# A change to a kernel

A Trainium2 kernel in raw Bass for eight cores. Each change is traced through the code before it is run; then its result is given, and at the end why.

## The inputs

From the reference program:

~~~python
kernel_name = 'mk_prb_d1_jaxref_2048_6a91f2'
def setup_inputs(seed: int = 0):
    np.random.seed(seed)
    _w = jnp.asarray
    def _L0_attn_setup():
        import jax, jax.numpy as jnp
        import numpy as np
        DIM = 2048
        N_HEADS = 32
        N_KV_HEADS = 8
        ROPE_THETA = 10000.0
        def _rope(x, theta):
            B, N, H, D = x.shape
            freq = theta ** (-(jnp.arange(D // 2, dtype=jnp.float32) * (2.0 / D)))
            phase = jnp.arange(N, dtype=jnp.float32)[:, None] * freq[None, :]
            c = jnp.cos(phase)[None, :, None, :]
            s = jnp.sin(phase)[None, :, None, :]
            x0, x1 = (x[..., 0::2], x[..., 1::2])
            return jnp.stack([x0 * c - x1 * s, x0 * s + x1 * c], axis=-1).reshape(B, N, H, D)
        key = jax.random.key(seed)
        k0, k1, k2, k3, k4 = jax.random.split(key, 5)
        B, N = (2, 1024)
        kv_dim = DIM // (N_HEADS // N_KV_HEADS)
        return {'x': jax.random.normal(k0, (B, N, DIM), jnp.float32), 'wq': jax.random.normal(k1, (DIM, DIM), jnp.float32) * 0.02, 'wk': jax.random.normal(k2, (DIM, kv_dim), jnp.float32) * 0.02, 'wv': jax.random.normal(k3, (DIM, kv_dim), jnp.float32) * 0.02, 'wo': jax.random.normal(k4, (DIM, DIM), jnp.float32) * 0.02}
    _L0_attn_in = _L0_attn_setup()
    def _L0_ffn_setup():
        import jax, jax.numpy as jnp
        import numpy as np
        EPS = 1e-05
        def _quant_weight(w):
            scale = jnp.mean(jnp.abs(w)) + EPS
            wq = jnp.clip(jnp.round(w / scale), -1.0, 1.0)
            return (wq, scale)
        def _quant_act(x):
            s = jnp.max(jnp.abs(x), axis=-1, keepdims=True) / 127.0 + EPS
            xq = jnp.clip(jnp.round(x / s), -128.0, 127.0)
            return (xq, s)
        def _qlinear(x, w):
            wq, ws = _quant_weight(w)
            xq, xs = _quant_act(x)
            y = jnp.einsum('bsi,oi->bso', xq, wq)
            return y * xs * ws
        key = jax.random.key(seed)
        k1, k2, k3, k4 = jax.random.split(key, 4)
        H, I = (2048, 8192)
        x = jax.random.normal(k1, (4, 4096, H), dtype=jnp.float32)
        w_gate = jax.random.normal(k2, (I, H), dtype=jnp.float32) * (1.0 / np.sqrt(H))
        w_up = jax.random.normal(k3, (I, H), dtype=jnp.float32) * (1.0 / np.sqrt(H))
        w_down = jax.random.normal(k4, (H, I), dtype=jnp.float32) * (1.0 / np.sqrt(I))
        return {'x': x, 'w_gate': w_gate, 'w_up': w_up, 'w_down': w_down}
    _L0_ffn_in = _L0_ffn_setup()
    _d = {
        "L0_attn_x": _L0_attn_in["x"],
        "L0_attn_wq": _L0_attn_in["wq"],
        "L0_attn_wk": _L0_attn_in["wk"],
        "L0_attn_wv": _L0_attn_in["wv"],
        "L0_attn_wo": _L0_attn_in["wo"],
        "L0_ffn_w_gate": _L0_ffn_in["w_gate"],
        "L0_ffn_w_up": _L0_ffn_in["w_up"],
        "L0_ffn_w_down": _L0_ffn_in["w_down"],
    }
    _x0 = _d["L0_attn_x"]
    _d["L0_attn_x"] = jax.random.normal(jax.random.fold_in(jax.random.key(seed), 1), (8, 2048, 2048), dtype=_x0.dtype)
    del _x0
    return _d
~~~

## The kernel

This version passes the check below. Parts that the changes do not touch are left out, as marked.

~~~python
import numpy as np
import ml_dtypes
import concourse.bass as bass
import concourse.mybir as mybir
from concourse.bass_utils import run_bass_kernel_spmd
F32 = mybir.dt.float32
BF16 = mybir.dt.bfloat16
F16 = mybir.dt.float16
F8 = mybir.dt.float8e4
AF = mybir.ActivationFunctionType
ALU = mybir.AluOpType
AXX = mybir.AxisListType.X
T = 2048
D = 2048
KV = 512
I = 8192
NH = 32
NKV = 8
NT = 16
NP = 4
NU = NT * NP
DC = 16
ICN = 64
MAGIC = float(np.float32(1.5 * 2.0 ** 23))
NEG = -1.0e30
WN = float(2048 * 8192)
_NC_CACHE = {}
def n_max(u):
    return u // NP + 1
# ... lines 30 to 43 stand in the diff
    if t < 0:
        return 2
    u, s = BLK[t]
    nx = n_max(u + 1) if u + 1 < NU else 0
    return min(ST0[min(u + 3, NU)], ST0[u + 1] + -(-(s + 1) * nx // n_max(u)) + 3, NB)
def weighted_count(t):
    if t < 0:
        return 0
    u, s = BLK[t]
    return max(ST0[u] + s - 1 - (1 if s == 2 else 0), 0)
def maxima_of(t):
    return BLK[max_count(t - 1):max_count(t)]
def weighted_of(t):
    return BLK[weighted_count(t - 1):weighted_count(t)]
def last_maxima(t):
    return [v for v, s in maxima_of(t) if s == n_max(v) - 1] if t >= 0 else []
def last_weighted(t):
    return [v for v, s in weighted_of(t) if s == n_max(v) - 1] if t >= 0 else []
def shift_of(t):
    return [v for back in (1, 2) for v in last_maxima(t - back) if min(t - back + 2, ST0[v] - 1) == t]
def key_flip(u):
    i, p = u // NP, u % NP
    return i + 1 < NT and p == (1 if i <= 1 else 2)
def ring_uses():
# ... lines 68 to 86 left out
    for t, (u, s) in enumerate(BLK):
        i, p = u // NP, u % NP
# ... lines 89 to 91 left out
        if s == 0 and u + 3 < NU:
            use("q", u + 3)
        if s == side_step(u) and i + 1 < NT:
# ... lines 95 to 104 left out
        if s == n_max(u) - 1:
            if key_flip(u):
                use("kt", i + 1)
            if u + 3 < NU:
# ... lines 109 to 112 left out
def rope_uses():
    r = {("k", 0): 0, ("q", 0): 1, ("q", 1): 2, ("q", 2): 3}
    for u in range(NU):
        if u + 3 < NU:
            r["q", u + 3] = len(r)
        if u % NP == 1 and u // NP + 1 < NT:
            r["k", u // NP + 1] = len(r)
# ... lines 120 to 123 left out
NS = 64
SWEEPS = ("a1", "b", "a6", "c5", "a7", "c3", "a4")
WFORM = {"a1": 0, "b": 2, "a6": 5, "c5": 4, "a7": 6, "c3": 1, "a4": 3}
XFORM = {"a1": 3, "b": 4, "a6": 1, "c5": 0, "a7": 2, "c3": 5, "a4": 6}
HSWEEPS = ("a1", "d4", "b", "a6", "c5", "a7", "c3")
HFORM = {"d4": 3, "a1": 0, "b": 2, "a6": 5, "c5": 4, "a7": 6, "c3": 7}
DFORM = {"d4": 1, "a1": 0, "b": 2, "a6": 5, "c5": 4, "a7": 6, "c3": 3}
NA = 16
def down_jobs(st):
    return range(-(-max(st - NA - 1, 0) * NS // (NS - NA - 1)), -(-max(st - NA, 0) * NS // (NS - NA - 1)))
def by_scalar(n):
    return n < 32 and n % 5 in (1, 3)
def scalar_rounded(n):
    return sum(by_scalar(m) for m in range(min(n, 31) + 1))
def vector_rounded(n):
    return n + 1 - scalar_rounded(n)
def pieces():
    at = {}
    for st in range(NS):
        if st + 1 < NS:
# ... lines 144 to 151 stand in the diff
    return at
PIECE = pieces()
def build_nc():
    nc = bass.Bass("TRN2", target_bir_lowering=False)
    x_d = nc.dram_tensor("x", [T, D], F32, kind="ExternalInput")
    wq_d = nc.dram_tensor("wq", [D, D], F32, kind="ExternalInput")
    wk_d = nc.dram_tensor("wk", [D, KV], F32, kind="ExternalInput")
    wv_d = nc.dram_tensor("wv", [D, KV], F32, kind="ExternalInput")
    wo_d = nc.dram_tensor("wo", [D, D], F32, kind="ExternalInput")
    wg_d = nc.dram_tensor("wgT", [D, I], F32, kind="ExternalInput")
    wu_d = nc.dram_tensor("wuT", [D, I], F32, kind="ExternalInput")
    wd_d = nc.dram_tensor("wdT", [I, D], F32, kind="ExternalInput")
    cs_d = nc.dram_tensor("cs", [128, NT * 96], F32, kind="ExternalInput")
    mask_d = nc.dram_tensor("mask", [128, 128], BF16, kind="ExternalInput")
    pm_d = nc.dram_tensor("maskT", [128, 128], BF16, kind="ExternalInput")
    bm_d = nc.dram_tensor("maskrow", [128, 512], BF16, kind="ExternalInput")
    id_d = nc.dram_tensor("ident", [128, 128], BF16, kind="ExternalInput")
    idf_d = nc.dram_tensor("identf", [128, 128], F32, kind="ExternalInput")
    y_d = nc.dram_tensor("y", [T, D], F32, kind="ExternalOutput")
    xqT_d = nc.dram_tensor("xqT_s", [128, DC * T], F16, kind="Internal")
# ... lines 172 to 176 left out
    sx_d = nc.dram_tensor("sx_s", [1, T], F32, kind="Internal")
    f_d = nc.dram_tensor("f_s", [1, T], F32, kind="Internal")
    A = nc.alloc_sbuf_tensor
    arena = A("arena", [128, 104192], BF16)
    def at(off, n, dt):
        ap = arena[:, off // 2:off // 2 + n * 4 // 2 if dt == F32 else off // 2 + (n if dt != F8 else n // 2)]
        return ap if dt == BF16 else ap.bitcast(dt)
    wbig = at(0, 32 * 1024, BF16)
    xbuf = at(161792, 2 * D, F32)
    f32a = at(178176, 2 * D, F32)
    csb = at(194560, 2048, BF16)
    atb = at(198656, 2048, BF16)
    stg0 = at(202752, 1024, F32)
    wrow = at(206848, 256, F32)[0:1, :]
    xform = tuple(at(k, 8 * 1024, F16) for k in (145408, 14336, 161792, 65536, 81920, 98304, 114688))
    rmgt = at(30720, 3 * 2 * 1024, F32)
    rm = rmgt[:, 0:2048]
    gt = tuple(rmgt[:, 2048 + 1024 * k:3072 + 1024 * k] for k in (0, 1, 3, 2))
    wslot = tuple(at(k, 7 * 1024, F16) for k in (131072, 0))
    sxb = at(55296, T, F32)
# ... lines 197 to 203 stand in the diff
    wdb = tuple(at(131072 + 8192 * k, 16 * 512, F8) for k in range(3))
    hst = tuple(at(155648 + 4096 * k, 1024, F32) for k in range(5))
    cp = tuple(at(176128 + 4096 * k, 1024, F32) for k in range(4))
    yt = tuple(at(192512 + 2048 * k, 512, F32) for k in range(4))
    fb = at(200704, 1024, F32)
    wq = at(0, 16 * 2048, BF16)
    wk = at(65536, 16 * 512, BF16)
    wv = at(81920, 16 * 512, BF16)
    kt = at(98304, 4 * 2048, BF16)
    vv = at(114688, 16 * 512, BF16)
    xs = at(131072, D, F32)
    xnb = at(139264, D, BF16)
    xqb = at(143360, D, BF16)
    xnT = (at(147456, D, BF16), at(151552, D, BF16))
    xqT = at(155648, D, F16)
    qf = (at(159744, 512, F32), at(161792, 512, F32))
    rot = at(163840, 512, F32)
    qb = (at(165888, 512, BF16), at(166912, 512, BF16))
    qT = (at(167936, 512, BF16), at(168960, 512, BF16), at(169984, 512, BF16), at(193792, 512, BF16))
    pT = tuple(at(171008 + 2048 * k, 1024, BF16) for k in range(4))
# ... lines 224 to 227 left out
    wpg = at(185344, 1024, F32)
    wpu = at(189440, 1024, F32)
# ... lines 230 to 250 left out
    wsums = A("wsums", [128, 384], F32)
    wred = A("wred", [128, 3], F32)
    wsum3 = A("wsum3", [128, 3], F32)
    wscl = A("wscl", [128, 3], F32)
    wsinv = A("wsinv", [128, 3], F32)
    sxwu = A("sxwu", [128, NT], F32)
    rowt = A("rowt", [16, 128], F32)
    hm, sh_all, shinv, fq, shwd = (wsums[:, k * NT:(k + 1) * NT] for k in range(5))
    nmagv = A("nmagv", [128, 1], F32)
    zerov = A("zerov", [128, 1], F32)
    magv = A("magv", [128, 1], F32)
    P = nc.alloc_psum_tensor
    pair = [P("pair%d" % k, [128, 1024], F32) for k in range(4)]
    pO, pL = pair[3][:, 0:512], pair[3][:, 512:1024]
    pA, pB = pair[0][:, 0:512], pair[0][:, 512:1024]
    pH = pair[3]
    S = nc.alloc_semaphore
    v_const, d_const, d_cs = S("v_const"), S("d_const"), S("d_cs")
    d_wk, d_wv, d_wq = S("d_wk"), S("d_wv"), [S("d_wq%d" % p) for p in range(NP)]
    full = [S("full%d" % k) for k in range(3)]
    free = [S("free%d" % k) for k in range(3)]
    d_x, v_var, s_rstd, v_negmr, s_xn = S("d_x"), S("v_var"), S("s_rstd"), S("v_negmr"), S("s_xn")
    v_sx, p_xnb, s_xr, v_xq, d_xqT = S("v_sx"), S("p_xnb"), S("s_xr"), S("v_xq"), S("d_xqT")
# ... lines 274 to 280 stand in the diff
    d_wo = [S("d_wo%d" % k) for k in range(4)]
    d_a = [S("d_a0"), S("d_a1")]
    d_x2 = [S("d_x20"), S("d_x21")]
    t_o, v_o, d_y1 = S("t_o"), S("v_o"), [S("d_y10"), S("d_y11")]
    d_raw = [S("d_raw%d" % k) for k in range(4)]
    v_xf = S("v_xf")
    d_g0, s_g0 = S("d_g0"), S("s_g0")
    d_st, s_pc, v_wj, v_wd, d_wdq = [S("d_st%d" % k) for k in range(3)], S("s_pc"), S("v_wj"), S("v_wd"), S("d_wdq")
    v_wf, t_p, s_cp, v_rd = S("v_wf"), S("t_p"), S("s_cp"), S("v_rd")
    v_gm, p_gm, s_sg, v_h, v_rm = S("v_gm"), S("p_gm"), S("s_sg"), S("v_h"), S("v_rm")
    d_h = [S("d_h%d" % k) for k in range(4)]
    t_rm, v_hm, v_f, t_fT, v_fT, d_fT = S("t_rm"), S("v_hm"), S("v_f"), S("t_fT"), S("v_fT"), S("d_fT")
    d_fb, d_hs, v_hs, v_hf = [S("d_fb0"), S("d_fb1")], [S("d_hs%d" % k) for k in range(5)], S("v_hs"), [S("v_hf%d" % k) for k in range(4)]
    v_hm0, s_hs, p_hm = S("v_hm0"), S("s_hs"), S("p_hm")
    d_wb, t_wb, t_ds, s_dc, v_dr = [S("d_wb%d" % k) for k in range(3)], S("t_wb"), S("t_ds"), S("s_dc"), S("v_dr")
    d_yl, v_y, d_y = [S("d_yl%d" % k) for k in range(4)], S("v_y"), [S("d_yo%d" % k) for k in range(4)]
    oab = (csb, atb)
    qbank = (pair[1][:, 0:512], pair[1][:, 512:1024])
    def pre_src(wt, k):
        return wt.ap().rearrange("(c p) o -> p c o", p=128)[:, k // 8, (k % 8) * 1024:(k % 8) * 1024 + 1024]
    def pre_down(k):
        return wd_d.ap().rearrange("(c p) o -> p c o", p=128)[:, k // 2, (k % 2) * 1024:(k % 2) * 1024 + 1024]
    def w_src(q, k):
        return (wg_d, wu_d)[q % 2].ap().rearrange("(c p) o -> p c o", p=128)[
# ... lines 305 to 333 left out
    def pe(t):
# ... lines 335 to 356 left out
        def queries(u):
            project(("q", u), u // NP, wq, 2048, (u % NP) * 512)
# ... lines 359 to 361 left out
        def causal(key, rows):
            for eo in range(2):
                t.matmul(bank(key, eo), identb[:], rows.unsqueeze(1).broadcast_to([128, 4, 128]), start=True, stop=False)
        def max_scores(u, s):
            i, p = u // NP, u % NP
# ... lines 367 to 385 left out
        def shift_rows(u):
# ... lines 387 to 389 left out
            t.matmul(bank(key), msh[u % 2], identb[:].unsqueeze(1).broadcast_to([128, 4, 128]),
                     start=True, stop=True).then_inc(filled(key))
        def scores(u, s):
            p, j = u % NP, key_block(u, s)
# ... lines 394 to 405 left out
        def weighted(u, s):
            p, j, n = u % NP, key_block(u, s), n_max(u)
# ... lines 408 to 445 left out
        for st, (u, s) in enumerate(BLK):
            i, p, n = u // NP, u % NP, n_max(u)
# ... lines 448 to 450 left out
            for v, b in weighted_of(st):
                if b == 0:
                    wait_read(t, ("v", v // NP))
                weighted(v, b)
            for v, b in maxima_of(st):
                if b == 0:
                    wait_read(t, ("qt", v))
                if b == v // NP:
                    wait_read(t, ("kt", b))
                max_scores(v, b)
            if s == 0 and u + 3 < NU:
# ... lines 462 to 467 left out
            if s == side_step(u) and i + 1 < NT:
# ... lines 469 to 476 left out
            if s == n - 1:
                if key_flip(u):
                    rot_flip(("kt", i + 1), ("k", i + 1))
                if u + 3 < NU:
# ... lines 481 to 485 left out
        t.wait_ge(v_ao, NU)
# ... lines 487 to 504 left out
        for st in range(NS):
            q = st
            A = pair[st % 2]
# ... lines 508 to 510 left out
            def sweep(name, dst, first):
# ... lines 512 to 517 left out
                ins.then_inc(t_p)
# ... lines 519 to 552 left out
            if st == NA:
                t.wait_ge(d_drow, 16)
                t.wait_ge(v_h, 4 * (NA // 2))
# ... lines 556 to 558 left out
            if st == NA:
                t.wait_ge(v_dscl, 1)
        t.wait_ge(v_rd, 3 * NS)
        t.wait_ge(v_h, 2 * NS)
        t.wait_ge(v_rm, NS)
# ... lines 564 to 569 left out
        t.wait_ge(v_fT, 1)
# ... lines 571 to 611 left out
    def dve(v):
# ... lines 613 to 630 left out
        def x_scale(i):
            v.wait_ge(s_xn, i + 1)
            v.reduce_max(xmax[:], xs, axis=AXX, apply_absolute_value=True)
# ... lines 634 to 662 left out
        def max_block(u, s):
            i = u // NP
            key = ("max", u, s)
            wait_full(v, key)
            if s < 4 * (i // 4):
                v.tensor_reduce(mx4[:, :, s % 4, s // 4], both(key).rearrange("p (e t) -> p e t", e=2),
                                AXX, ALU.max).then_inc(read(key))
# ... lines 670 to 672 left out
            v.tensor_reduce(mx3[:, :, slot], blk, AXX, ALU.max).then_inc(read(key))
        def shift_parts(u):
            i = u // NP
# ... lines 676 to 678 left out
            v.tensor_reduce(mfin[:], mx3[:, :, 0:i // 4 + i % 4 + 1], AXX, ALU.max)
# ... lines 680 to 692 left out
        def absum(k):
            v.wait_ge(d_pu, 16 * (k + 1))
            v.reduce_sum(wsums[:, 128 + k:129 + k], wpu, axis=AXX, apply_absolute_value=True).then_inc(v_abs)
# ... lines 696 to 710 left out
        xq_evict(0)
        x_stats(1)
        x_rstd(1)
        x_scale(1)
        x_quant(1)
        k_evict(0)
        q_evict(0)
        q_evict(1)
        q_evict(2)
        for w in range(2):
            max_block(w, 0)
            shift_parts(w)
            shift_evict(w)
        for st, (u, s) in enumerate(BLK):
            i, p, n = u // NP, u % NP, n_max(u)
            for w in last_weighted(st - 1):
                out_scale(w)
            for w, b in maxima_of(st):
                max_block(w, b)
                if b == n_max(w) - 1:
# ... lines 731 to 737 stand in the diff
                    x_evict(i + 1)
                if p == 2:
                    xq_evict(i + 1)
            if s == n - 1:
                if p == 1 and i + 2 < NT:
                    x_rstd(i + 2)
                if p == 2 and i + 2 < NT:
                    x_scale(i + 2)
                if p == 3 and i + 2 < NT:
                    x_quant(i + 2)
                if key_flip(u):
                    k_evict(i + 1)
                if u + 3 < NU:
                    q_evict(u + 3)
            for w in shift_of(st):
                shift_evict(w)
        for w in last_weighted(NB - 1):
            out_scale(w)
        out_scale(NU - 1)
        v.wait_ge(s_abs, 128)
        v.drain()
        for w in range(2):
            v.reduce_sum(wred[:, w:w + 1], wsums[:, w * 128:(w + 1) * 128], axis=AXX)
        v.drain().then_inc(v_wred)
        def shares(q, k):
            lo = wf(q, 2 * k)
            v.wait_ge(s_g0, 2 * k + 2) if q == 0 else v.wait_ge(s_pc, PIECE["w", q, 2 * k + 1] + 1)
# ... lines 765 to 775 left out
        for i in range(NT):
# ... lines 777 to 794 left out
            if i == 3:
                v.wait_ge(t_wsum, 1)
                pHv = pH[:, 0:256].rearrange("p (k t) -> p k t", t=2)
                for w in range(2):
                    v.reduce_sum(wsum3[:, w:w + 1], pHv[:, :, w], axis=AXX)
                v.drain()
                v.tensor_scalar(wscl[:, 0:2], wsum3[:, 0:2], 1.0 / WN, epsv[:], ALU.mult, ALU.add)
                v.drain()
                v.reciprocal(wsinv[:, 0:2], wscl[:, 0:2])
                v.tensor_scalar(sxwu[:], sx_all[:], wscl[:, 1:2], None, ALU.mult).then_inc(v_wscl)
                v.wait_ge(t_sxT, 1)
                v.tensor_copy(rowt[:], pair[2][0:16, 0:128]).then_inc(v_sxT)
            if i == 12:
                combine(0)
        for k in range(4):
            v.wait_ge(d_raw[k], 16)
        v.wait_ge(t_o, 4 * NT)
        v.drain()
        v.tensor_tensor(t2, b22, t1, ALU.subtract).then_inc(v_xf)
        v.tensor_tensor(t3, b22, b12, ALU.subtract).then_inc(v_xf)
        v.drain()
# ... lines 816 to 824 stand in the diff
            v.tensor_tensor(gt[k], src, gt[k], ALU.mult).then_inc(v_h)
        def running_max(b):
            v.drain()
            two = rmgt[:, 2048:6144].rearrange("p (k b t) -> p b t k", k=2, b=2)[:, b]
            half = rm[:, b * 1024:(b + 1) * 1024]
            v.reduce_max(ut[1], two, axis=AXX, apply_absolute_value=True)
            v.drain()
            v.tensor_tensor(half, ut[1], half, ALU.max).then_inc(v_rm)
        def corner(st, k, b, psum, cnt, order):
            n = st // 2
            dst = gt[k] if st % 2 == 0 else ut[k]
            v.wait_ge(t_p, 7 * st + cnt)
            v.wait_ge(s_cp, 3 * st + (1, 2, 3)[k])
            if st % 2 == 0 and n:
                v.wait_ge(d_h[k], 16 * n)
            v.tensor_tensor(dst, psum[:], ut[k], ALU.add).then_inc(v_rd)
            if st % 2:
                hidden(n, k, b, ut[k], order)
                if k == 1:
                    running_max(1)
        def last_corner(st):
            n = st // 2
            A = pair[st % 2]
            v.wait_ge(t_p, 7 * st + 7)
# ... lines 849 to 853 left out
                v.wait_ge(s_sg, 4 * n + 4)
                v.tensor_tensor(gt[3], A[:], gt[3], ALU.mult).then_inc(v_h)
                running_max(0)
        def down_share(j):
            v.wait_ge(s_pc, PIECE["d", j, 1] + 1)
            if j:
                v.wait_ge(d_wdq, 32 * j)
            v.tensor_scalar(wdf[0], wtmp, 1.0, -1.0, ALU.min, ALU.max, saturate=False).then_inc(v_wj)
            v.drain()
            v.tensor_tensor(df(4), df(1), df(0), ALU.subtract, saturate=False)
            v.tensor_tensor(df(6), df(3), df(1), ALU.subtract, saturate=False)
            v.drain()
            v.tensor_tensor(df(5), df(3), df(4), ALU.subtract, saturate=False)
            v.drain()
            v.tensor_tensor(df(1), df(2), df(5), ALU.subtract, saturate=False).then_inc(v_wd)
        for st in range(NS):
            A, B, C = pair[st % 2], pair[2], pair[3]
            if st:
                last_corner(st - 1)
# ... lines 873 to 882 stand in the diff
                shares(st + 1, 0)
                shares(st + 1, 1)
                combine(st + 1)
# ... lines 886 to 893 stand in the diff
                v.reduce_sum(wsum3[:, 2:3], pair[1][:, 0:128], axis=AXX)
                v.drain()
                v.tensor_scalar(wscl[:, 2:3], wsum3[:, 2:3], 1.0 / WN, epsv[:], ALU.mult, ALU.add)
                v.drain()
                v.reciprocal(wsinv[:, 2:3], wscl[:, 2:3]).then_inc(v_dscl)
        last_corner(NS - 1)
        v.wait_ge(t_rm, 1)
        v.reduce_max(hm[:, 0:8], pair[0].ap().rearrange("p (i t) -> p i t", t=128), axis=AXX)
        v.wait_ge(t_rm, 2)
        v.reduce_max(hm[:, 8:16], pair[1].ap().rearrange("p (i t) -> p i t", t=128), axis=AXX)
        v.drain()
        v.tensor_mul(hm[:], hm[:], sxwu[:])
        v.drain()
        v.tensor_scalar(sh_all[:], hm[:], 1.0 / 127.0, epsv[:], ALU.mult, ALU.add)
        v.drain()
        v.reciprocal(shinv[:], sh_all[:])
        v.tensor_scalar(shwd[:], sh_all[:], wscl[:, 2:3], None, ALU.mult)
        v.drain()
        v.tensor_mul(fq[:], shinv[:], sxwu[:]).then_inc(v_f)
        v.wait_ge(t_fT, 1)
        v.tensor_copy(rowt[:], pair[2][0:16, 0:128]).then_inc(v_fT)
        def h_round(g, lo, hi):
            fbg = fb[:, (g % 2) * 512:(g % 2) * 512 + 512]
            for j in range(lo, hi):
# ... lines 918 to 921 left out
                if n < 32:
                    v.wait_ge(d_hs[n % 5], 16 * (n // 5 + 1))
                    v.tensor_tensor(slot, slot, fbg.unsqueeze(1).broadcast_to([128, 2, 512]), ALU.mult).then_inc(v_hm0)
# ... lines 925 to 952 left out
        v.wait_ge(d_fb[0], 16)
# ... lines 954 to 981 left out
    def act(s):
# ... lines 983 to 996 left out
            wait_full(s, key)
            if r >= 2:
                s.wait_ge(p_rope, r - 1)
            s.activation(qf[r % 2], bank(key), AF.Copy, scale=scale).then_inc(read(key))
        def v_evict(i):
            wait_full(s, ("v", i))
            s.activation(vv[:, i * 512:(i + 1) * 512], bank(("v", i)), AF.Copy).then_inc(read(("v", i)))
        def weights(u, k):
            g = ST0[u] + k
            wait_full(s, ("exp", u, k))
            if g >= 4:
                s.wait_ge(t_av, g - 3)
            s.activation(pT[g % 4], both(("exp", u, k)), AF.Exp).then_inc(read(("exp", u, k)))
        def inverse_sum(u):
            s.wait_ge(t_av, ST0[u + 1])
            if u:
                s.wait_ge(v_ao, u)
            s.activation(linv, pL[:], AF.Ln)
            s.drain()
# ... lines 1016 to 1022 stand in the diff
        for i in range(2):
            x_rstd(i)
            x_norm(i)
            x_round(i)
        rot_evict(("k", 0), 1.0)
        rot_evict(("q", 0), 0.125)
        v_evict(0)
        rot_evict(("q", 1), 0.125)
        rot_evict(("q", 2), 0.125)
        for st, (u, b) in enumerate(BLK):
            i, p, n = u // NP, u % NP, n_max(u)
# ... lines 1034 to 1040 stand in the diff
            if b == side_step(u) and i + 1 < NT:
                if p == 1:
                    rot_evict(("k", i + 1), 1.0)
                if p == 3:
                    v_evict(i + 1)
            if b == n // 2 and i + 2 < NT:
                if p == 1:
                    x_rstd(i + 2)
                if p == 2:
                    x_norm(i + 2)
                if p == 3:
                    x_round(i + 2)
        inverse_sum(NU - 1)
        def piece(slot, out, scale, out_in):
            s.activation(slot, slot, AF.Identity, bias=magv[:], scale=scale)
            s.drain()
            return s.activation(out, out_in, AF.Identity, bias=nmagv[:])
        s.wait_ge(v_wscl, 1)
        for j in range(4):
            s.wait_ge(d_g0, 16 * (j + 1))
            piece(stg0, w_out(0, j), wsinv[:, 0:1],
                  stg0.rearrange("p (c e o) -> p c e o", c=4, e=2)).then_inc(s_g0)
        s.preload_act_table(AF.Silu)
        def w_piece(q, k):
            r = PIECE["w", q, k]
            if q >= 2:
                s.wait_ge(t_p, 7 * (q - 1))
            s.wait_ge(d_st[r % 3], 16 * (r // 3 + 1))
            piece(stg[r % 3], w_out(q, k), wsinv[:, q % 2:q % 2 + 1],
                  stg[r % 3].rearrange("p (c e o) -> p c e o", c=4, e=2)).then_inc(s_pc)
# ... lines 1071 to 1077 stand in the diff
                s.wait_ge(v_wj, j)
            else:
                s.wait_ge(v_dscl, 1)
            s.wait_ge(d_st[r % 3], 16 * (r // 3 + 1))
            piece(stg[r % 3], wtmp[:, k * 1024:(k + 1) * 1024], wsinv[:, 2:3], stg[r % 3]).then_inc(s_pc)
        def keep(st, k, psum, cnt):
            n = st // 2
            s.wait_ge(t_p, 7 * st + cnt)
            if st % 2:
                s.wait_ge(v_rd, 3 * (st - 1) + (1, 3, 2)[k])
            elif n and k == 1:
                s.wait_ge(v_rm, 2 * n)
            elif n:
                s.wait_ge(v_h, 4 * (n - 1) + (1, 3, 2)[k])
            s.activation(ut[k], psum[:], AF.Copy).then_inc(s_cp)
        def silu(n, k, order):
            s.wait_ge(v_gm, n + 1) if k == 3 else s.wait_ge(p_gm, 3 * n + order)
            s.activation(gt[k], gt[k], AF.Silu, scale=wscl[:, 0:1]).then_inc(s_sg)
        for st in range(NS):
            A, n = pair[st % 2], st // 2
            if st + 1 < NS:
                w_piece(st + 1, 0)
                w_piece(st + 1, 1)
            keep(st, 0, A, 1)
            if st + 1 < NS:
                w_piece(st + 1, 2)
                w_piece(st + 1, 3)
            keep(st, 1, A, 3)
            if st % 2:
                silu(n, 2, 2)
# ... lines 1108 to 1122 stand in the diff
                d_piece(j, 0)
                d_piece(j, 1)
            if st % 2 == 0:
                silu(n, 0, 1)
        def y_load(n):
            ti, col = tile_of(n)
            if n >= 4:
                s.wait_ge(d_y[n % 4], 16 * (n // 4))
            s.dma_start(yt[n % 4], y_d.ap()[ti * 128:(ti + 1) * 128, col:col + 512]).then_inc(d_yl[n % 4], 16)
        def y_store(n):
            ti, col = tile_of(n)
            s.wait_ge(v_y, n + 1)
            s.dma_start(y_d.ap()[ti * 128:(ti + 1) * 128, col:col + 512], yt[n % 4]).then_inc(d_y[n % 4], 16)
        def tile_of(n):
            r, blk, e = n // 8, n % 8 // 2, n % 2
            th, dh = ((0, 0), (1, 1), (1, 0), (0, 1))[blk]
            return 4 * (r // 2) + 2 * th + e, (r % 2) * 1024 + 512 * dh
        def hold(r, k, psum, cnt):
            s.wait_ge(t_ds, 7 * r + cnt)
            if r:
                s.wait_ge(v_y, 8 * (r - 1) + 2 * (0, 3, 1, 2)[k] + 2)
            s.activation(cp[k], psum[:], AF.Copy).then_inc(s_dc)
        s.wait_ge(v_rd, 3 * NS)
        s.wait_ge(v_h, 2 * NS)
# ... lines 1147 to 1176 left out
    def sp(y):
        def x_load(i):
            if i:
                y.wait_ge(v_xq, i)
            y.dma_start(xs, x_d.ap()[i * 128:(i + 1) * 128, :]).then_inc(d_x, 16)
        def xq_store(i):
            wait_read(y, ("xq", i, 0))
            wait_read(y, ("xq", i, 1))
            y.dma_start(xqT_d.ap().rearrange("p (c t) -> p c t", t=T)[:, :, i * 128:(i + 1) * 128],
                        xqT.rearrange("p (c t) -> p c t", t=128)).then_inc(d_xqT, 16)
        def a_store(u):
            y.wait_ge(v_ao, u + 1)
            y.dma_start(aT_d.ap()[:, u * 512:(u + 1) * 512], ao[u % 2]).then_inc(d_aT[u % 2], 16)
        x_load(0)
        y.dma_start(identb[:], id_d.ap()).then_inc(d_const, 16)
        y.dma_start(identf[:], idf_d.ap()).then_inc(d_const, 16)
        y.dma_start(mkeys, mask_d.ap()).then_inc(d_const, 16)
        y.dma_start(mqueries, pm_d.ap()).then_inc(d_const, 16)
        y.dma_start(bmask, bm_d.ap()).then_inc(d_const, 16)
        y.dma_start(cs, cs_d.ap()).then_inc(d_cs, 16)
        x_load(1)
        xq_store(0)
        for u in range(NU):
# ... lines 1200 to 1212 stand in the diff
                xq_store(i + 1)
        a_store(NU - 2)
        a_store(NU - 1)
# ... lines 1216 to 1222 stand in the diff
            if i >= 2:
                y.wait_ge(t_o, 4 * (i - 1))
            y.dma_start(oab[sl], aT_d.ap()[:, i * D:(i + 1) * D]).then_inc(d_a[sl], 16)
            if i >= 2:
                y.wait_ge(v_o, 4 * (i - 1))
            y.dma_start(xbuf[:, sl * D:(sl + 1) * D], x_d.ap()[i * 128:(i + 1) * 128, :]).then_inc(d_x2[sl], 16)
        def raw_load(k, c0, t0):
            y.dma_start(xform[3 + k].rearrange("p (c t) -> p c t", t=1024),
                        xqT_d.ap().rearrange("p (c t) -> p c t", t=T)[:, c0:c0 + 8, t0:t0 + 1024]
                        ).then_inc(d_raw[k], 16)
        o_load(0)
        for i in range(NT):
            if i + 1 < NT:
                o_load(i + 1)
            if i:
                y.wait_ge(v_o, 4 * i)
                y.dma_start(y_d.ap()[(i - 1) * 128:i * 128, :],
                            f32a[:, ((i - 1) % 2) * 2048:((i - 1) % 2 + 1) * 2048]).then_inc(d_y1[(i - 1) % 2], 16)
            if i == 0:
                y.wait_ge(v_wred, 1)
# ... lines 1243 to 1245 left out
            if i == 4:
                y.wait_ge(v_sxT, 1)
                y.dma_start(sx_d.ap().rearrange("o (p t) -> (o p) t", t=128), rowt[:]).then_inc(d_sxT, 16)
            if 4 <= i < 8:
                raw_load(i - 4, *((0, 0), (8, 0), (8, 1024), (0, 1024))[i - 4])
                if i > 4:
                    y.wait_ge(s_g0, i - 4)
                y.dma_start(stg0.rearrange("p (c o) -> p c o", c=4), w_src(0, i - 4)).then_inc(d_g0, 16)
        y.wait_ge(v_o, 4 * NT)
        y.dma_start(y_d.ap()[(NT - 1) * 128:NT * 128, :], f32a[:, 2048:4096]).then_inc(d_y1[1], 16)
        def stage_load(key, src):
            r = PIECE[key]
            if r >= 3:
                y.wait_ge(s_pc, r - 2)
            dst = stg[r % 3].rearrange("p (c o) -> p c o", c=4) if key[0] == "w" else stg[r % 3]
            y.dma_start(dst, src).then_inc(d_st[r % 3], 16)
        y.wait_ge(d_sxT, 16)
        y.dma_start(sxb, sx_d.ap().broadcast_to([128, T])).then_inc(d_sxb, 16)
        y.wait_ge(d_y1[0], 128)
        y.wait_ge(d_y1[1], 128)
        y.wait_ge(s_g0, 4)
        for st in range(NS):
            if st + 1 < NS:
# ... lines 1269 to 1276 stand in the diff
                y.wait_ge(d_dred, 16)
                y.dma_start(wrow[:, 0:128], partd_d.ap()).then_inc(d_drow, 16)
# ... lines 1279 to 1289 stand in the diff
                m = n - 3
                if m % 2 == 0:
                    y.wait_ge(t_wb, m // 2 + 1)
                else:
# ... lines 1294 to 1304 stand in the diff
            weight_load(n)
    def pool(g):
        def x_cast(i):
            g.wait_ge(s_xn, i + 1)
            if i:
                wait_full(g, ("xt", i - 1, 1))
            g.tensor_copy(xnb, xs).then_inc(p_xnb)
        def rope(key):
            r = ROPE[key]
            kind, i = key[0], key[1] // NP if key[0] == "q" else key[1]
            src, dst = qf[r % 2], qb[r % 2]
            wait_read(g, key)
            if r >= 2:
                old = ROPE_KEY[r - 2]
                wait_full(g, ("qt" if old[0] == "q" else "kt", old[1]))
            sv, rv, dv = (a.rearrange("p (h q f) -> p h q f", h=8, q=2) for a in (src, rot, dst))
            g.tensor_mul(rot.rearrange("p (h f) -> p h f", h=8), src.rearrange("p (h f) -> p h f", h=8),
                         cs[:, i * 96 + 32:i * 96 + 96].unsqueeze(1).broadcast_to([128, 8, 64]))
            g.tensor_mul(src.rearrange("p (h f) -> p h f", h=16), src.rearrange("p (h f) -> p h f", h=16),
                         cs[:, i * 96:i * 96 + 32].unsqueeze(1).broadcast_to([128, 16, 32]))
# ... lines 1325 to 1332 left out
        for p in range(NP):
# ... lines 1334 to 1344 left out
        for u in range(NU):
            i, p = u // NP, u % NP
            if u + 3 < NU:
                rope(("q", u + 3))
            if p == 1 and i + 1 < NT:
                rope(("k", i + 1))
            if p == 2 and i + 2 < NT:
                x_cast(i + 2)
        for og in range(4):
            g.dma_start(wbig.rearrange("p (c o) -> p c o", o=2048)[:, :, og * 512:(og + 1) * 512],
                        wo_d.ap().rearrange("(c p) o -> p c o", p=128)[:, :, og * 512:(og + 1) * 512]
                        ).then_inc(d_wo[og], 16)
        def h_store(n, k, order):
            a, b = ((0, 0), (0, 1), (1, 1), (1, 0))[k]
            g.wait_ge(v_h, 4 * n + order)
            g.dma_start(h_d.ap().rearrange("p (c t) -> p c t", t=T)[:, 2 * n + a, b * 1024:(b + 1) * 1024],
                        gt[k]).then_inc(d_h[k], 16)
        def forms_store(j):
            c, dp = j // 2, j % 2
            g.wait_ge(v_wd, j + 1)
            to = wdq_d.ap().rearrange("p (q f c o) -> p q f c o", q=2, f=7, c=32)[:, dp, :, c, :]
            g.dma_start(to[:, 0:4], wdf[0].rearrange("p (f o) -> p f o", f=4)).then_inc(d_wdq, 16)
            g.dma_start(to[:, 4:7], wdf[1].rearrange("p (f o) -> p f o", f=3)).then_inc(d_wdq, 16)
# ... lines 1368 to 1379 stand in the diff
            if st % 2 == 0:
                if n:
                    h_store(n - 1, 3, 4)
                gate_scale(st, 0, 0, 1)
            else:
# ... lines 1385 to 1392 stand in the diff
            else:
                h_store(n, 2, 2)
# ... lines 1395 to 1402 stand in the diff
            if n >= 5 and by_scalar(n - 5):
                g.wait_ge(s_hs, scalar_rounded(n - 5))
            elif n >= 5:
                g.wait_ge(v_hs, vector_rounded(n - 5))
            c0 = 2 * j
            g.dma_start(hst[n % 5].rearrange("p (c t) -> p c t", c=2),
                        h_d.ap().rearrange("p (c t) -> p c t", t=T)[:, c0:c0 + 2, 512 * gr:512 * gr + 512]
                        ).then_inc(d_hs[n % 5], 16)
        for k in range(4):
            g.wait_ge(d_h[k], 16 * 32)
        g.wait_ge(v_rm, NS)
        for n in range(3):
            h_load(n)
        for n in range(128):
            gr = n // 32
            if n + 3 < 128:
                h_load(n + 3)
            if n % 32 == 0:
                g.wait_ge(d_fb[gr % 2], 16 * (gr // 2 + 1))
# ... lines 1422 to 1424 left out
            fbg = fb[:, (gr % 2) * 512:(gr % 2) * 512 + 512]
            g.wait_ge(d_hs[n % 5], 16 * (n // 5 + 1))
            g.tensor_tensor(slot, slot, fbg.unsqueeze(1).broadcast_to([128, 2, 512]), ALU.mult).then_inc(p_hm)
# ... lines 1428 to 1435 left out
def _host_constants():
# ... lines 1437 to 1440 left out
    cs = np.concatenate([cv, sv, -sv], axis=1).astype(np.float32)
# ... lines 1442 to 1450 left out
    heads = [(2 * p + eo) * 4 + hh for p in range(NP) for hh in range(4) for eo in range(2)]
# ... lines 1452 to 1455 left out
def kernel(L0_attn_x, L0_attn_wq, L0_attn_wk, L0_attn_wv, L0_attn_wo,
# ... lines 1457 to 1474 left out
    return np.stack([np.asarray(r["y"], np.float32) for r in res.results], axis=0)
~~~

## The check

Each version is built for the chip and then run in the instruction-level simulator with its race detector on. The run must end, and the outputs must be finite and agree with the reference within bounds. A version can fail by a data race, a semaphore race, a deadlock, NaN or inf, wrong values, a read of memory that it has not written, or a refusal by the build. The simulator fills memory that was never written with NaN and refuses most reads of bytes that still belong to an earlier tile. The race detector takes semaphore waits and drains, with what follows from them, as order. Queue order serves between TensorE's matmuls and transposes, except in the row-tile case below; on another engine it does not order a compute instruction's write after an earlier compute instruction's read, whatever the distance. It also counts as data races, when nothing orders them, two engines on one PSUM bank and 32-partition quadrant, reads included; two matmuls from different row tiles of one tiling mode into one bank and quadrant; and two Pool instructions in which different Q7 cores both read or both write the same 16 partitions, the cores being counted from each operand's start partition. A wait on an engine's compute instruction covers its earlier compute instructions. Most reads of SBUF or PSUM bytes last written under another tensor's name are refused, padding included.

## Change 1, to the kernel above

~~~diff
--- before.py
+++ after.py
@@ -30,14 +30,18 @@
 def key_block(u, s):
     return u // NP if s == 0 else s - 1
 ST0 = [sum(n_max(v) for v in range(u)) for u in range(NU + 1)]
-PRE_N = [0] + [2] * 13 + [3] * 2
-PRE0 = [sum(PRE_N[v // NP] for v in range(u)) for u in range(NU + 1)]
+UP_N = [0] + [2] * 13 + [3] * 2
+GD_N = [0, 2] + [3] * 14
+UP0 = [sum(UP_N[v // NP] for v in range(u)) for u in range(NU + 1)]
+GD0 = [sum(GD_N[v // NP] for v in range(u)) for u in range(NU + 1)]
 def side_step(u):
     return min(n_max(u) - 1, max(1, n_max(u) // 2))
-def pre_at(u, s):
-    side = (0, 2, 0, 1)[u % NP]
-    n = PRE_N[u // NP]
-    return (n - min(side, n) if s == 0 else 0) + (min(side, n) if s == side_step(u) else 0)
+def up_pieces(u, s):
+    at = (side_step(u), n_max(u) - 1, 0) if u % NP == 1 else (0, side_step(u), n_max(u) - 1)
+    return [UP0[u] + k for k in range(UP_N[u // NP]) if at[k] == s]
+def gate_pieces(u, s):
+    at = (0, side_step(u), n_max(u) - 1)
+    return [GD0[u] + k for k in range(GD_N[u // NP]) if at[k] == s]
 BLK = [(u, s) for u in range(NU) for s in range(n_max(u))]
 NB = len(BLK)
 def max_count(t):
@@ -144,8 +148,8 @@
             for k in range(4):
                 at["w", st + 1, k] = len(at)
         if st < NA:
-            for k in range(6):
-                at["a", 6 * st + k] = len(at)
+            for k in range(5):
+                at["a", 5 * st + k] = len(at)
         for j in down_jobs(st):
             for k in range(2):
                 at["d", j, k] = len(at)
@@ -197,7 +201,6 @@
     ut = tuple(at(178176 + 4096 * k, 1024, F32) for k in range(3))
     stg = tuple(at(190464 + 4096 * k, 1024, F32) for k in range(3))
     wtmp = at(202752, 2048, F16)
-    wpre = at(202752, 1024, F32)
     wdf = (at(63488, 4 * 512, F8), at(206848, 3 * 512, F8))
     hform = tuple(at(16384 * k, 32 * 256, F16) for k in range(8))
     hraw = at(0, 4 * 32 * 256, F16)
@@ -274,7 +277,6 @@
     p_rope, v_msh, t_av, s_linv, v_ao, d_aT = (
         S("p_rope"), S("v_msh"), S("t_av"), S("s_linv"), S("v_ao"), [S("d_aT0"), S("d_aT1")])
     d_pg, d_pu, s_abs, v_abs = S("d_pg"), S("d_pu"), S("s_abs"), S("v_abs")
-    d_ab, v_ab = S("d_ab"), S("v_ab")
     v_wred, d_wred, d_wrow, t_wsum, v_wscl = S("v_wred"), S("d_wred"), S("d_wrow"), S("t_wsum"), S("v_wscl")
     v_dred, d_dred, d_drow, t_dsum, v_dscl = S("v_dred"), S("d_dred"), S("d_drow"), S("t_dsum"), S("v_dscl")
     t_sxT, v_sxT, d_sxT, d_sxb = S("t_sxT"), S("v_sxT"), S("d_sxT"), S("d_sxb")
@@ -731,7 +733,7 @@
                     shift_parts(w)
             if s == 0 and p == 1 and i + 2 < NT:
                 x_stats(i + 2)
-            for k in range(PRE0[u] + sum(pre_at(u, b) for b in range(s)), PRE0[u] + sum(pre_at(u, b) for b in range(s + 1))):
+            for k in up_pieces(u, s):
                 absum(k)
             if s == side_step(u) and i + 1 < NT:
                 if p == 0:
@@ -816,9 +818,6 @@
         v.tensor_tensor(b12, b21, t2, ALU.subtract).then_inc(v_xf)
         v.memset(rm, 0.0)
         v.wait_ge(d_sxb, 16)
-        def absum_down(k):
-            v.wait_ge(d_ab, 16 * (k + 1))
-            v.reduce_sum(wsums[:, 352 + k:353 + k], wpre, axis=AXX, apply_absolute_value=True).then_inc(v_ab)
         def hidden(n, k, b, src, order):
             v.wait_ge(s_sg, 4 * n + order)
             v.drain()
@@ -873,10 +872,8 @@
             corner(st, 0, 0, B, 2, 1)
             for j in down_jobs(st - 1)[1:]:
                 down_share(j)
-            if st < NA:
-                absum_down(2 * st)
             if st == NA:
-                v.wait_ge(s_pc, PIECE["a", 95] + 1)
+                v.wait_ge(s_pc, PIECE["a", 79] + 1)
                 v.drain()
                 v.reduce_sum(wred[:, 2:3], wsums[:, 256:384], axis=AXX).then_inc(v_dred)
             if st + 1 < NS:
@@ -886,8 +883,6 @@
             corner(st, 2, 1, A, 5, 2)
             for j in down_jobs(st)[:1]:
                 down_share(j)
-            if st < NA:
-                absum_down(2 * st + 1)
             corner(st, 1, 1, C, 6, 3)
             if st == NA:
                 v.wait_ge(t_dsum, 1)
@@ -1016,7 +1011,8 @@
             s.activation(linv, linv, AF.Exp, scale=-1.0).then_inc(s_linv)
         def absum(k):
             s.wait_ge(d_pg, 16 * (k + 1))
-            s.activation(wpg, wpg, AF.Abs, accum_out=wsums[:, k:k + 1]).then_inc(s_abs)
+            col = k if k < 128 else 128 + k
+            s.activation(wpg, wpg, AF.Abs, accum_out=wsums[:, col:col + 1]).then_inc(s_abs)
         s.add_instruction(mybir.InstLoadActFuncSet(
             name=s.bass.get_next_instruction_name(), act_func_set_id=6, ins=[], outs=[]))
         s.wait_ge(v_const, 1)
@@ -1034,7 +1030,7 @@
             weights(u, b)
             for w in last_weighted(st):
                 inverse_sum(w)
-            for k in range(PRE0[u] + sum(pre_at(u, c) for c in range(b)), PRE0[u] + sum(pre_at(u, c) for c in range(b + 1))):
+            for k in gate_pieces(u, b):
                 absum(k)
             if b == 0 and u + 3 < NU:
                 rot_evict(("q", u + 3), 0.125)
@@ -1071,7 +1067,7 @@
         def absum_down(k):
             r = PIECE["a", k]
             s.wait_ge(d_st[r % 3], 16 * (r // 3 + 1))
-            s.activation(stg[r % 3], stg[r % 3], AF.Abs, accum_out=wsums[:, 256 + k:257 + k]).then_inc(s_pc)
+            s.activation(stg[r % 3], stg[r % 3], AF.Abs, accum_out=wsums[:, 304 + k:305 + k]).then_inc(s_pc)
         def d_piece(j, k):
             r = PIECE["d", j, k]
             if j:
@@ -1108,15 +1104,15 @@
                 silu(n, 1, 3)
             if st < NA:
                 for k in range(3):
-                    absum_down(6 * st + k)
+                    absum_down(5 * st + k)
             for j in down_jobs(st)[:1]:
                 d_piece(j, 0)
             keep(st, 2, pair[3], 4)
             if st % 2:
                 silu(n, 3, 4)
             if st < NA:
-                for k in range(3, 6):
-                    absum_down(6 * st + k)
+                for k in range(3, 5):
+                    absum_down(5 * st + k)
             for j in down_jobs(st)[:1]:
                 d_piece(j, 1)
             for j in down_jobs(st)[1:]:
@@ -1200,13 +1196,17 @@
             i, p = u // NP, u % NP
             if p == 0 and i + 2 < NT:
                 x_load(i + 2)
-            for k in range(PRE0[u], PRE0[u + 1]):
-                if k:
-                    y.wait_ge(s_abs, k)
-                y.dma_start(wpg, pre_src(wg_d, k)).then_inc(d_pg, 16)
-                if k:
-                    y.wait_ge(v_abs, k)
-                y.dma_start(wpu, pre_src(wu_d, k)).then_inc(d_pu, 16)
+            for c in range(3):
+                k = GD0[u] + c
+                if k < GD0[u + 1]:
+                    if k:
+                        y.wait_ge(s_abs, k)
+                    y.dma_start(wpg, pre_src(wg_d, k) if k < 128 else pre_down(k - 128)).then_inc(d_pg, 16)
+                k = UP0[u] + c
+                if k < UP0[u + 1]:
+                    if k:
+                        y.wait_ge(v_abs, k)
+                    y.dma_start(wpu, pre_src(wu_d, k)).then_inc(d_pu, 16)
             if u >= 2:
                 a_store(u - 2)
             if p == 2 and i + 1 < NT:
@@ -1216,7 +1216,7 @@
         y.wait_ge(d_aT[0], 8 * NU)
         y.wait_ge(d_aT[1], 8 * NU)
         y.wait_ge(d_xqT, 16 * NT)
-        y.wait_ge(s_abs, 128)
+        y.wait_ge(s_abs, 176)
         y.wait_ge(v_abs, 128)
         def o_load(i):
             sl = i % 2
@@ -1269,8 +1269,8 @@
                 for k in range(4):
                     stage_load(("w", st + 1, k), w_src(st + 1, k))
             if st < NA:
-                for k in range(6 * st, 6 * st + 6):
-                    stage_load(("a", k), pre_down(k))
+                for k in range(5 * st, 5 * st + 5):
+                    stage_load(("a", k), pre_down(48 + k))
             if st == NA:
                 y.wait_ge(v_dred, 1)
                 y.dma_start(partd_d.ap().rearrange("o (p t) -> (o p) t", t=1), wred[:, 2:3]).then_inc(d_dred, 16)
@@ -1279,11 +1279,6 @@
             for j in down_jobs(st):
                 for k in range(2):
                     stage_load(("d", j, k), d_src(j, k))
-        y.wait_ge(v_fT, 1)
-        y.dma_start(f_d.ap().rearrange("o (p t) -> (o p) t", t=128), rowt[:]).then_inc(d_fT, 16)
-        def factor_load(g):
-            y.dma_start(fb[:, (g % 2) * 512:(g % 2) * 512 + 512],
-                        f_d.ap()[:, 512 * g:512 * g + 512].broadcast_to([128, 512])).then_inc(d_fb[g % 2], 16)
         def weight_load(n):
             r, k, half = n // 14, n % 14 // 2, n % 2
             if n >= 3:
@@ -1294,11 +1289,18 @@
                     y.wait_ge(t_ds, m // 2 + 1)
             off = ((r % 2) * 7 + DFORM[HSWEEPS[k]]) * 16384 + half * 8192
             y.dma_start(wdb[n % 3], wdq_d.ap()[:, off:off + 8192]).then_inc(d_wb[n % 3], 16)
+        y.wait_ge(d_wdq, 32 * NS)
+        y.wait_ge(t_p, 7 * NS)
+        weight_load(0)
+        y.wait_ge(v_fT, 1)
+        y.dma_start(f_d.ap().rearrange("o (p t) -> (o p) t", t=128), rowt[:]).then_inc(d_fT, 16)
+        def factor_load(g):
+            y.dma_start(fb[:, (g % 2) * 512:(g % 2) * 512 + 512],
+                        f_d.ap()[:, 512 * g:512 * g + 512].broadcast_to([128, 512])).then_inc(d_fb[g % 2], 16)
         y.wait_ge(d_fT, 16)
         factor_load(0)
         factor_load(1)
-        y.wait_ge(d_wdq, 32 * NS)
-        for n in range(112):
+        for n in range(1, 112):
             if n in (28, 56):
                 y.wait_ge(v_hs, vector_rounded(n // 28 * 32 - 1))
                 factor_load(n // 28 + 1)
@@ -1368,12 +1370,6 @@
         def gate_scale(st, k, b, order):
             g.wait_ge(v_rd, 3 * st + order)
             g.tensor_tensor(gt[k], gt[k], sxb[:, b * 1024:(b + 1) * 1024], ALU.mult).then_inc(p_gm)
-        def pre_load(k):
-            if k:
-                g.wait_ge(v_ab, k)
-            g.dma_start(wpre, pre_down(96 + k)).then_inc(d_ab, 16)
-        g.wait_ge(s_g0, 4)
-        pre_load(0)
         g.wait_ge(d_sxb, 16)
         for st in range(NS):
             n = st // 2
@@ -1385,8 +1381,6 @@
                 h_store(n, 0, 1)
             for j in down_jobs(st - 1)[1:]:
                 forms_store(j)
-            if st < NA:
-                pre_load(2 * st + 1)
             if st % 2 == 0:
                 gate_scale(st, 2, 1, 2)
                 gate_scale(st, 1, 1, 3)
@@ -1395,8 +1389,6 @@
                 h_store(n, 1, 3)
             for j in down_jobs(st)[:1]:
                 forms_store(j)
-            if st + 1 < NA:
-                pre_load(2 * st + 2)
         h_store(NS // 2 - 1, 3, 4)
         def h_load(n):
             gr, j = n // 32, n % 32
~~~

### Trace

1. The diff, hunk by hunk.
 - Tables: `PRE_N`/`pre_at` become `UP_N`, `GD_N`, `UP0`, `GD0`, `up_pieces`, `gate_pieces`, which choose the blocks for the absolute-sum pieces.
 - `pieces()`: five "a" pieces per step instead of six.
 - `wpre`, `d_ab`, `v_ab` and DVE's `absum_down` go.
 - DVE attention loop: `up_pieces(u, s)` selects `absum(k)` (buffer `wpu`, semaphores `d_pu`, `v_abs`).
 - DVE wait at `st == NA`: `PIECE["a", 79]`.
 - ACT: `gate_pieces`, with column `k` or `128 + k` of `wsums`; `absum_down` writes from column 304.
 - SP: gate and up loads are interleaved, `d_pg` has 176 loads, the end wait is `s_abs` 176, and the staged source is `pre_down(48 + k)`.
 - SP tail: `weight_load(0)` and the `d_wdq` wait move ahead of the `v_fT` wait, with a new wait `t_p >= 7 * NS`.
 - Pool: `pre_load` and the `s_g0` wait go.

2. Table totals. `UP_N` has 1 + 13 + 2 = 16 entries, and 13·2 + 2·3 = 32 times four gives 128 up pieces. `GD_N` gives 2 + 14·3 = 44, times four 176: 128 gate pieces and 48 of the down matrix. The staged down pieces are 5·16 = 80, and 48 + 80 = 128. Both `y.wait_ge(s_abs, 176)` and `y.wait_ge(v_abs, 128)` match the totals.

3. Columns of `wsums`. Gate pieces take 0..127, DVE's `wsums[:, 128 + k:...]` takes 128..255, ACT's `128 + k` for k = 128..175 takes 256..303, and `304 + k` for k = 0..79 takes 304..383. Nothing overlaps, and `wsums[:, 256:384]` is written in full. Does `v.wait_ge(s_abs, 128)` cover columns 256..303 for the down reduction? That reduction waits on `s_pc` at `PIECE["a", 79] + 1`, a later ACT compute instruction, and a wait on an engine's compute instruction covers its earlier compute instructions. Closed.

4. Gate pieces on ACT. At i = 1, n = 2 and `side_step` is min(1, 1) = 1, so `at = (0, 1, 1)` with two pieces: piece 0 at s = 0, piece 1 at s = 1. At i = 2, n = 3 and `at = (0, 1, 2)`. At i = 15, n = 16, `at = (0, 8, 15)`. The pieces always run in ascending order. The load of gate piece k waits `s_abs >= k`, met by the previous piece, and `s.wait_ge(d_pg, 16 * (k + 1))` follows that load. The order is sound.

5. Up pieces on DVE, p other than 1. `at = (0, side_step(u), n_max(u) - 1)`. At i = 1 the two pieces fall at s = 0 and 1; at i = 13 (n = 14) at 0 and 7; at i = 14 (n = 15) the three pieces fall at 0, 7 and 14. The order is ascending and agrees with SP's load order.

6. Up pieces on DVE, p = 1. `at = (side_step(u), n_max(u) - 1, 0)`. For i = 1, u = 5: both pieces have s = 1, and the list comprehension yields them as 0 then 1. For i = 13, u = 53: side 7 and last 13, in order. With two pieces the third entry, 0, is never used. Is it used when `UP_N` is 3? For i = 14, u = 57: n = 15, `side_step` = min(14, 7) = 7, `at = (7, 14, 0)`, and `UP_N[14] = 3`. So s = 0 yields `[UP0[57] + 2]`, s = 7 yields `UP0[57]`, and s = 14 yields `UP0[57] + 1`. The program order is 2, 0, 1.

7. The numbers at u = 57. `UP0[56]` is 4·26 = 104, and u = 56 adds 3, so `UP0[57] = 107`. At s = 0 DVE issues `absum(109)`, whose first line is `v.wait_ge(d_pu, 16 * (k + 1))`, that is, `d_pu >= 1760`, or 110 completed up loads. At that point DVE has done pieces 0..106, so `v_abs` is 107.

8. Can SP supply load 109? SP issues loads in ascending k, each behind `if k: y.wait_ge(v_abs, k)`. Load 107 passes with `v_abs` = 107. Load 108 needs `v_abs >= 108`, which is `absum(107)`, placed by DVE at s = 7 of the same u. DVE is still at s = 0. So `d_pu` stops at 16·108 = 1728, below 1760, and the increment of `v_abs` that load 108 needs is behind DVE's own blocked wait. The Trainium skill states that the VectorE queue is strict FIFO, so the later `absum(107)` cannot pass the wait. The printed increments of `d_pu` and `v_abs` are only SP's load and DVE's `absum`. The cycle does not depend on timing.

9. Does SP's interleaving block anything earlier? For u = 4 onwards SP goes gate 0, up 0, gate 1, up 1, then gate 2. Gate 1 waits for ACT's first block of u, and gate 2 for the side step. `a_store(u - 2)` and `xq_store` come after these waits, which the blocks of u itself satisfy before its last block. No earlier cycle appears in the printed lines for i = 1..13.

10. New operands before the block. `wpg` is [128, 1024] fp32 and `pre_down(k - 128)` has the same [128, 1024] shape, with k - 128 at most 47. ACT reads it under the same name after `d_pg`. The single `wpg` buffer is reloaded only after `s_abs >= k`. No race is seen there.

11. Remaining places. Staging order: for each step PIECE lists w, then five a, then d; ACT runs four `w_piece`, three `absum_down`, two more, and `down_jobs(st)` is empty for st < 16, so `s_pc` still counts in PIECE order. Moved `weight_load(0)`: the bytes at 131072 are `wslot[0]`, and `t_p >= 7 * NS` covers the last matmul reading them, while `d_wdq` at 32·NS covers the stores it reads. Removing Pool's `pre_load` leaves `wtmp` free of an alias and takes away no wait that a printed line still needs.

12. Forecast. The other places close on the printed lines; the order 2, 0, 1 at u = 57 blocks DVE on `d_pu` while SP is blocked on `v_abs`, on every schedule. The run should stop there, with a deadlock between SP and DVE about 14/16 of the way through the query rows.

Verdict before the run: it deadlocks (chance of passing: 3 in 100).

### Result

The version deadlocked.

~~~text
DeadlockException: Deadlock detected!
simulate(): machine quiescent with 5 timeline(s) still parked — deadlock:
  Core 0: DVE waits for SP, SP waits for DVE.
  Core 0: DVE is stuck at I-27278 (EventSemaphore, just before kernel.py:697): d_pu (Sem133) is 1728 and must be >= 1760. SP I-38040 (DMACopy, kernel.py:1209) would add 16, but comes 1 instruction after I-38039, where SP is stuck; 19 more instructions would add to it.
  Core 0: SP is stuck at I-38039 (EventSemaphore, just before kernel.py:1209): v_abs (Sem135) is 107 and must be >= 108. DVE I-27279 (TensorReduce, kernel.py:697) would add 1, but comes 1 instruction after I-27278, where DVE is stuck; 20 more instructions would add to it.
  Core 0: PE is stuck at I-9923 (EventSemaphore, just before kernel.py:402): free1 (Sem113) is 392 and must be >= 393. DVE I-27281 (TensorReduce, kernel.py:670) would add 1, but comes 3 instructions after I-27278, where DVE is stuck; 71 more instructions would add to it.
  Core 0: PL is stuck at I-40072 (EventSemaphore, just before kernel.py:1323): free2 (Sem114) is 393 and must be >= 397. ACT I-33613 (Activation, kernel.py:1004) would add 1, but comes 8 instructions after I-33605, where ACT is stuck; 70 more instructions would add to it.
  Core 0: ACT is stuck at I-33605 (EventSemaphore, just before kernel.py:1004): full1 (Sem110) is 393 and must be >= 394. PE I-9927 (Matmult, kernel.py:406) would add 1, but comes 4 instructions after I-9923, where PE is stuck; 70 more instructions would add to it.
~~~

## Trying a fix

Steps 6 to 8 found it: `d_pu` at 1728 of 1760 and `v_abs` at 107 of 108 are the u = 57 cycle. The `0` in `up_pieces` set it off, for u = 61 too. Ascending pieces are needed where `UP_N` is 3; `gate_pieces` already has them.

~~~diff
--- before.py
+++ after.py
@@ -38,5 +38,5 @@
     return min(n_max(u) - 1, max(1, n_max(u) // 2))
 def up_pieces(u, s):
-    at = (side_step(u), n_max(u) - 1, 0) if u % NP == 1 else (0, side_step(u), n_max(u) - 1)
+    at = (side_step(u), n_max(u) - 1) if u % NP == 1 and u // NP + 2 < NT else (0, side_step(u), n_max(u) - 1)
     return [UP0[u] + k for k in range(UP_N[u // NP]) if at[k] == s]
 def gate_pieces(u, s):
~~~

At u = 57 and 61 the pieces now run at blocks 0, side and last, as at u = 56, which the run got through. Block 0 is free there, since `x_stats(i + 2)` needs i + 2 < NT. Totals stay at 128, and i = 1..13 keep their places. The risk is a fault behind the deadlock: the staged tail, the moved `weight_load(0)` and the dropped Pool wait never ran. The printed lines order them, so a pass is likely. Chance of passing: 88 in 100.

The patched version passed the check.

The patched version passed, so the columns, the staging and the moved `weight_load(0)` also hold in the simulator, though no run tested them alone; it was not run on a chip. The patch cures the fault and gives up nothing: for i = 14 and 15 the `p == 1` pieces keep their three blocks, now in load order, and the earlier rows are unchanged. No other printed place needs mending. The try's words "The printed lines order them" go too far for the moved `weight_load(0)`: PE's matmuls on those bytes and its waits for `d_wb` stand in left-out lines.

## Why change 1 failed

The deciding rule comes from the code: a single-buffer producer loads in index order, so its in-order consumer must consume in that order. The earlier kernel walked consecutive ranges of k, always ascending, so its table could move pieces between blocks but not swap them. A chip would hang too, since both waits are in the program.

The trace in hindsight. The forecast was right. Steps 6 to 8 decided it, and they hold.

Step 9 is false in two places. "For u = 4 onwards SP goes gate 0, up 0, gate 1, up 1, then gate 2": u = 4 to 7 have only two gate pieces, and from u = 56 an up 2 follows. "which the blocks of u itself satisfy before its last block": the first loads wait on pieces of u - 1 (from u = 5), and at u = 5 up 1 waits on a piece in block 1, which is the last. Step 11 says that `wtmp` is left free of an alias, but only `wpre` went: `stg0` still has its bytes and `fb` overlaps half of them.

The patched version ran past the deadlock to the end, which bears out steps 3 and 11 on the columns, the staging and the moved `weight_load(0)` in the simulator.

To carry over. When a change spreads the pieces of a single-buffered load over blocks by a table, list the consumption order for every table form and length that occurs, and compare each whole list with the loader's order.
